# A change to a kernel

A Trainium2 kernel in Tile for eight cores. Each change is traced through the code before it is run; then its result is given, and at the end why.

## The inputs

From the reference program:

~~~python
kernel_name = 'mk_adj_ffn_d1_adj_r2_58db5b'
~~~

The reference program's inputs, by name, type and shape, before any split over the cores:

~~~text
x: bfloat16 [16, 512, 256]
adj: bfloat16 [16, 512, 512]
L0_gnn_W1: bfloat16 [512, 256]
L0_gnn_b1: bfloat16 [512]
L0_gnn_gamma: bfloat16 [512]
L0_gnn_beta: bfloat16 [512]
L0_gnn_W2: bfloat16 [256, 512]
L0_gnn_b2: bfloat16 [256]
L0_ffn_router_w: bfloat16 [256, 4]
L0_ffn_router_b: bfloat16 [4]
L0_ffn_expert_w: bfloat16 [4, 256, 256]
L0_ffn_expert_b: bfloat16 [4, 256]
L0_ffn_out_w: bfloat16 [256, 256]
L0_ffn_out_b: bfloat16 [256]
L0_ffn_norm_w: bfloat16 [256]
~~~

## The kernel

This version passes the check below.

~~~python
import concourse.bass as bass
import concourse.tile as tile
from concourse import mybir
from concourse.replica_groups import get_cc_xor_peer_info
F32 = mybir.dt.float32
BF = mybir.dt.bfloat16
ALU = mybir.AluOpType
ACT = mybir.ActivationFunctionType
AX = mybir.AxisListType
ALL = ("core_a", "core_b", "hbm")
def input_shard_spec():
    return {"x": (ALL, None, None), "adj": (ALL, None, None)}
def kernel(tc, ins, outs):
    nc = tc.nc
    out = outs[0]
    x, adj = ins["x"], ins["adj"]
    v, s, g, pe = nc.vector, nc.scalar, nc.gpsimd, nc.tensor
    with (
        tc.tile_pool(name="const", bufs=1) as cp,
        tc.tile_pool(name="work", bufs=2) as wp,
        tc.tile_pool(name="small", bufs=2) as sp,
        tc.psum_pool(name="ps", bufs=4) as pp,
    ):
        ring = [0]
        def bank(shape, dt=F32):
            return pp.tile(shape, dt, tag=f"b{ring[0]}", name="b")
        xs, adjs = [], []
        for n in range(2):
            xs.append(cp.tile([128, 4, 256], BF, name=f"x{n}"))
            adjs.append(cp.tile([128, 4, 512], BF, name=f"adj{n}"))
        w1 = cp.tile([128, 4, 256], BF, name="w1")
        w2 = cp.tile([128, 2, 512], BF, name="w2")
        ew = cp.tile([128, 2, 4, 256], BF, name="ew")
        ow = cp.tile([128, 2, 256], BF, name="ow")
        rw = cp.tile([128, 2, 4], BF, name="rw")
        b1c = cp.tile([128, 4], BF, name="b1c")
        ebb = cp.tile([128, 4, 256], BF, name="ebb")
        gam = cp.tile([128, 512], BF, name="gam")
        bet = cp.tile([128, 512], BF, name="bet")
        b2b = cp.tile([128, 256], BF, name="b2b")
        rbb = cp.tile([128, 4], BF, name="rbb")
        obb = cp.tile([128, 256], BF, name="obb")
        nwb = cp.tile([128, 256], BF, name="nwb")
        def row(name):
            t = ins[name]
            return t[:].rearrange("(o f) -> o f", o=1).partition_broadcast(128)
        s.preload_act_table_set("silu_and_others")
        warm = cp.tile([128, 512], BF, name="warm")
        v.memset(warm[:], 0.0)
        wps = bank([128, 512])
        for _ in range(11):
            pe.matmul(wps[:], lhsT=warm[:, 0:128], rhs=warm[:], start=True, stop=True)
        adj0 = adj[0].rearrange("(p j) d -> p j d", j=4)
        nc.sync.dma_start(out=xs[0][:], in_=x[0].rearrange("(p j) d -> p j d", j=4))
        for jj in range(2):
            nc.sync.dma_start(out=adjs[0][:, 2 * jj:2 * jj + 2, :], in_=adj0[:, 2 * jj:2 * jj + 2, :])
        nc.sync.dma_start(out=xs[1][:], in_=x[1].rearrange("(p j) d -> p j d", j=4))
        nc.sync.dma_start(out=adjs[1][:], in_=adj[1].rearrange("(p j) d -> p j d", j=4))
        nc.sync.dma_start(out=w1[:], in_=ins["L0_gnn_W1"][:, :].rearrange("(a p) d -> p a d", p=128))
        nc.sync.dma_start(out=w2[:], in_=ins["L0_gnn_W2"][:, :].rearrange("(a p) d -> p a d", p=128))
        nc.sync.dma_start(out=b1c[:], in_=ins["L0_gnn_b1"][:].rearrange("(a p) -> p a", p=128))
        nc.sync.dma_start(out=gam[:], in_=row("L0_gnn_gamma"))
        nc.sync.dma_start(out=bet[:], in_=row("L0_gnn_beta"))
        nc.sync.dma_start(out=b2b[:], in_=row("L0_gnn_b2"))
        nc.sync.dma_start(out=rw[:], in_=ins["L0_ffn_router_w"][:, :].rearrange("(a p) e -> p a e", p=128))
        nc.sync.dma_start(out=rbb[:], in_=row("L0_ffn_router_b"))
        nc.sync.dma_start(out=ebb[:].rearrange("p e h -> p (e h)"),
                          in_=ins["L0_ffn_expert_b"][:, :].rearrange("(o e) h -> o (e h)", o=1).partition_broadcast(128))
        for e in range(4):
            nc.sync.dma_start(out=ew[:, :, e, :], in_=ins["L0_ffn_expert_w"][e].rearrange("(a p) h -> p a h", p=128))
        nc.sync.dma_start(out=ow[:], in_=ins["L0_ffn_out_w"][:, :].rearrange("(a p) h -> p a h", p=128))
        nc.sync.dma_start(out=obb[:], in_=row("L0_ffn_out_b"))
        nc.sync.dma_start(out=nwb[:], in_=row("L0_ffn_norm_w"))
        ident = cp.tile([128, 128], BF, name="ident")
        g.memset(ident[:], 0.0)
        g.affine_select(
            out=ident[:], in_=ident[:], compare_op=ALU.not_equal, fill=1.0, base=0,
            pattern=[[-1, 128]], channel_multiplier=1,
        )
        onec = cp.tile([128, 1], BF, name="onec")
        v.memset(onec[:], 1.0)
        mhalf = cp.tile([128, 4], F32, name="mhalf")
        v.memset(mhalf[:], -0.5)
        thr = cp.tile([128, 4, 4], F32, name="thr")
        v.memset(thr[:], 0.0)
        for i in range(4):
            v.memset(thr[:, i, i:i + 1], 1.0)
            if i:
                v.memset(thr[:, i, 0:i], -1.2e-38)
        def rsqrt(dst, src, eps, floor=0.0, eng=v):
            w = dst.shape[-1]
            t = sp.tile([128, w], F32, name=f"rsq_t{w}")
            eng.tensor_scalar(out=t[:], in0=src, scalar1=floor, scalar2=eps, op0=ALU.max, op1=ALU.add)
            return lambda lo, hi: g.tensor_tensor(out=dst[:, lo:hi], in0=t[:, lo:hi], in1=mhalf[:, lo:hi], op=ALU.pow)
        st_ = [dict(), dict()]
        def adj_h(n):
            hs = wp.tile([128, 4, 512], BF, name="hs")
            for j in range(4):
                v.tensor_scalar(out=hs[:, j, :], in0=adjs[n][:, j, :], scalar1=0.0, scalar2=None, op0=ALU.not_equal)
            ht = wp.tile([128, 4, 512], BF, name="ht")
            tps = []
            for kk in range(2):
                tp = bank([128, 2, 512], BF)
                for k2 in range(2):
                    k = 2 * kk + k2
                    for j in range(4):
                        pe.transpose(out=tp[:, k2, j * 128:(j + 1) * 128], in_=hs[:, j, k * 128:(k + 1) * 128],
                                     identity=ident[:])
                if kk == 0:
                    s.copy(out=ht[:, 0:2, :], in_=tp[:])
                tps.append(tp)
            cps = bank([128, 8])
            for k in range(4):
                for j in range(4):
                    pe.matmul(cps[:, k:k + 1], lhsT=hs[:, j, k * 128:(k + 1) * 128], rhs=onec[:],
                              start=(j == 0), stop=(j == 3))
                pe.matmul(cps[:, 4 + k:5 + k], lhsT=adjs[n][:, 0, k * 128:(k + 1) * 128], rhs=ident[:, 0:1],
                          start=True, stop=True)
            st_[n].update(hs=hs, ht=ht, cps=cps, tp=tps[1])
        def adj_t(n):
            ht, cps = st_[n]["ht"], st_[n]["cps"]
            be = sp.tile([128, 4], F32, name="be")
            wc = sp.tile([128, 4], BF, name="wc")
            v.tensor_copy(out=ht[:, 2:4, :], in_=st_[n]["tp"][:])
            v.tensor_copy(out=wc[:], in_=cps[:, 4:8])
            v.tensor_scalar(out=be[:], in0=cps[:, 0:4], scalar1=1.0, scalar2=None, op0=ALU.max)
            v.reciprocal(out=be[:], in_=be[:])
            st_[n].update(be=be, wc=wc)
        def ln1_stats(n):
            st = sp.tile([128, 4, 6], F32, name="st_a")
            mv = sp.tile([128, 4, 2], F32, name="mv_a")
            rs = sp.tile([128, 4], F32, name="rs_a")
            for j in range(4):
                v.bn_stats(out=st[:, j, :], in_=xs[n][:, j, :])
            for j in range(4):
                v.bn_aggr(out=mv[:, j, :], in_=st[:, j, :])
            rsqrt(rs[:], mv[:, :, 1], 1e-5)(0, 4)
            st_[n].update(mv=mv, rs=rs)
        def ln1_norm(n):
            mv, rs = st_[n]["mv"], st_[n]["rs"]
            xl = wp.tile([128, 4, 256], BF, name="xln")
            for j in range(4):
                v.tensor_scalar(
                    out=xl[:, j, :], in0=xs[n][:, j, :], scalar1=mv[:, j, 0:1], scalar2=rs[:, j:j + 1],
                    op0=ALU.subtract, op1=ALU.mult,
                )
            st_[n].update(xl=xl)
        def deg(n):
            ht, wc = st_[n]["ht"], st_[n]["wc"]
            dps = bank([128, 4])
            for j in range(4):
                for k in range(4):
                    pe.matmul(dps[:, j:j + 1], lhsT=ht[:, k, j * 128:(j + 1) * 128], rhs=wc[:, k:k + 1],
                              start=(k == 0), stop=(k == 3))
            d0 = sp.tile([128, 4], F32, name="d0")
            v.tensor_scalar(out=d0[:], in0=dps[:], scalar1=1.2e-38, scalar2=None, op0=ALU.max)
            v.reciprocal(out=d0[:], in_=d0[:])
            dnc = sp.tile([128, 4], F32, name="dnc")
            v.scalar_tensor_tensor(out=dnc[:], in0=dps[:], scalar=0.0, in1=d0[:], op0=ALU.is_gt, op1=ALU.mult)
            dnh = sp.tile([128, 4], BF, name="dnh")
            v.tensor_copy(out=dnh[:], in_=dnc[:])
            dbp = bank([128, 512])
            for j in range(4):
                pe.matmul(dbp[:, j * 128:(j + 1) * 128], lhsT=dnh[:, j:j + 1].to_broadcast([128, 128]), rhs=ident[:],
                          start=True, stop=True)
            db = wp.tile([128, 512], BF, name="db")
            s.copy(out=db[:], in_=dbp[:])
            st_[n].update(dn=dnc, db=db)
        def xbias(n):
            xbt = wp.tile([128, 4, 256], BF, name="xb")
            for j in range(4):
                g.tensor_tensor(out=xbt[:, j, :], in0=xs[n][:, j, :], in1=b2b[:], op=ALU.add)
                g.tensor_tensor(out=xbt[:, j, :], in0=xbt[:, j, :], in1=st_[n]["xl"][:, j, :], op=ALU.add)
            st_[n].update(xb=xbt)
        def edges(n, src):
            hs, be = st_[n]["hs"], st_[n]["be"]
            ms = wp.tile([128, 4, 256], BF, name="ms")
            for kk in range(2):
                mp = bank([128, 2, 256])
                for k2 in range(2):
                    k = 2 * kk + k2
                    for j in range(4):
                        pe.matmul(mp[:, k2, :], lhsT=hs[:, j, k * 128:(k + 1) * 128], rhs=src[:, j, :],
                                  start=(j == 0), stop=(j == 3))
                for k2 in range(2):
                    k = 2 * kk + k2
                    s.activation(out=ms[:, k, :], in_=mp[:, k2, :], func=ACT.Copy, scale=be[:, k:k + 1])
            return ms
        w1t = cp.tile([128, 2, 512], BF, name="w1t")
        w2t = cp.tile([128, 4, 256], BF, name="w2t")
        bWb = cp.tile([128, 256], F32, name="bWb")
        def weights1():
            tp = bank([128, 2, 512], BF)
            for d in range(2):
                for a in range(4):
                    pe.transpose(out=tp[:, d, a * 128:(a + 1) * 128], in_=w1[:, a, d * 128:(d + 1) * 128],
                                 identity=ident[:])
            s.copy(out=w1t[:], in_=tp[:])
        def weights2():
            w2g = cp.tile([128, 2, 512], F32, name="w2g")
            w2b = cp.tile([128, 2, 512], BF, name="w2b")
            sm = cp.tile([128, 2], F32, name="w2sum")
            bw = cp.tile([128, 2], F32, name="w2bw")
            w2c = cp.tile([128, 2, 512], BF, name="w2c")
            r512 = 512.0 ** 0.5
            for a in range(2):
                v.scalar_tensor_tensor(out=w2g[:, a, :], in0=w2[:, a, :], scalar=r512, in1=gam[:], op0=ALU.mult,
                                       op1=ALU.mult, accum_out=sm[:, a:a + 1])
                v.scalar_tensor_tensor(out=w2b[:, a, :], in0=w2[:, a, :], scalar=1.0, in1=bet[:], op0=ALU.mult,
                                       op1=ALU.mult, accum_out=bw[:, a:a + 1])
            v.tensor_scalar(out=sm[:], in0=sm[:], scalar1=1.0 / 512, scalar2=None, op0=ALU.mult)
            for a in range(2):
                v.tensor_scalar(out=w2c[:, a, :], in0=w2g[:, a, :], scalar1=sm[:, a:a + 1], scalar2=None,
                                op0=ALU.subtract)
            bwh = cp.tile([128, 2], BF, name="w2bwh")
            v.tensor_copy(out=bwh[:], in_=bw[:])
            tp2 = bank([128, 4, 256], BF)
            for h in range(4):
                for a in range(2):
                    pe.transpose(out=tp2[:, h, a * 128:(a + 1) * 128], in_=w2c[:, a, h * 128:(h + 1) * 128],
                                 identity=ident[:])
            s.copy(out=w2t[:], in_=tp2[:])
            bp = bank([128, 256])
            for a in range(2):
                pe.matmul(bp[:, a * 128:(a + 1) * 128], lhsT=bwh[:, a:a + 1].to_broadcast([128, 128]), rhs=ident[:],
                          start=True, stop=True)
            s.copy(out=bWb[:], in_=bp[:])
        def conv1_edges(n):
            st_[n].update(ms=edges(n, st_[n]["xl"]))
        def conv1_nodes(n):
            ht, ms = st_[n]["ht"], st_[n]["ms"]
            tt = wp.tile([128, 2, 512], BF, name="tt")
            for d in range(2):
                tps = bank([128, 512])
                for k in range(4):
                    pe.matmul(tps[:], lhsT=ms[:, k, d * 128:(d + 1) * 128], rhs=ht[:, k, :],
                              start=(k == 0), stop=(k == 3))
                v.tensor_tensor(out=tt[:, d, :], in0=tps[:], in1=st_[n]["db"][:], op=ALU.mult)
            st_[n].update(tt=tt)
        def hidden(n):
            tt = st_[n]["tt"]
            rt = wp.tile([128, 4, 512], BF, name="rt")
            sq = wp.tile([128, 4, 512], BF, name="sq")
            for h in range(4):
                zp = bank([128, 512])
                for d in range(2):
                    pe.matmul(zp[:], lhsT=w1t[:, d, h * 128:(h + 1) * 128], rhs=tt[:, d, :],
                              start=(d == 0), stop=(d == 1))
                s.activation(out=rt[:, h, :], in_=zp[:], func=ACT.Relu, bias=b1c[:, h:h + 1])
                v.tensor_tensor(out=sq[:, h, :], in0=rt[:, h, :], in1=rt[:, h, :], op=ALU.mult)
            stp = bank([128, 8])
            for j in range(4):
                for h in range(4):
                    pe.matmul(stp[:, j:j + 1], lhsT=rt[:, h, j * 128:(j + 1) * 128], rhs=onec[:],
                              start=(h == 0), stop=(h == 3))
            for j in range(4):
                for h in range(4):
                    pe.matmul(stp[:, 4 + j:5 + j], lhsT=sq[:, h, j * 128:(j + 1) * 128], rhs=onec[:],
                              start=(h == 0), stop=(h == 3))
            mu = sp.tile([128, 4], F32, name="mu")
            m2 = sp.tile([128, 4], F32, name="m2")
            v.tensor_copy(out=mu[:], in_=stp[:, 0:4])
            v.scalar_tensor_tensor(out=m2[:], in0=mu[:], scalar=-1.0 / 512, in1=mu[:], op0=ALU.mult, op1=ALU.mult)
            v.tensor_tensor(out=m2[:], in0=stp[:, 4:8], in1=m2[:], op=ALU.add)
            rs = sp.tile([128, 4], F32, name="rsg")
            powr = rsqrt(rs[:], m2[:], 512e-5)
            powr(0, 2)
            powr(2, 4)
            y0 = wp.tile([128, 4, 256], BF, name="y0")
            for jj in range(2):
                yp = bank([128, 2, 256])
                for j2 in range(2):
                    j = 2 * jj + j2
                    for h in range(4):
                        pe.matmul(yp[:, j2, :], lhsT=rt[:, h, j * 128:(j + 1) * 128], rhs=w2t[:, h, :],
                                  start=(h == 0), stop=(h == 3))
                for j2 in range(2):
                    j = 2 * jj + j2
                    v.scalar_tensor_tensor(out=y0[:, j, :], in0=yp[:, j2, :], scalar=rs[:, j:j + 1], in1=bWb[:],
                                           op0=ALU.mult, op1=ALU.add)
            st_[n].update(y0=y0)
        def conv2(n):
            ht = st_[n]["ht"]
            ms = edges(n, st_[n]["y0"])
            x2 = []
            for jj in range(2):
                xj = wp.tile([128, 2, 256], BF, name=f"x2_{jj}")
                op_ = bank([128, 2, 256])
                for j2 in range(2):
                    j = 2 * jj + j2
                    for k in range(4):
                        pe.matmul(op_[:, j2, :], lhsT=ht[:, k, j * 128:(j + 1) * 128], rhs=ms[:, k, :],
                                  start=(k == 0), stop=(k == 3))
                for j2 in range(2):
                    j = 2 * jj + j2
                    v.scalar_tensor_tensor(out=xj[:, j2, :], in0=op_[:, j2, :], scalar=st_[n]["dn"][:, j:j + 1],
                                           in1=st_[n]["xb"][:, j, :], op0=ALU.mult, op1=ALU.add)
                x2.append(xj)
            st_[n].update(x2=x2, xf=[None] * 2, xt=[None] * 2, mk=[None] * 2, res=[None] * 2)
        def route(n, u):
            x2 = st_[n]["x2"][u]
            xf = wp.tile([128, 2, 256], BF, name=f"xf{u}")
            st = sp.tile([128, 2, 6], F32, name=f"st_b{u}")
            mv = sp.tile([128, 2, 2], F32, name=f"mv_b{u}")
            rs = sp.tile([128, 2], F32, name=f"rs_b{u}")
            for j in range(2):
                v.bn_stats(out=st[:, j, :], in_=x2[:, j, :])
                v.bn_aggr(out=mv[:, j, :], in_=st[:, j, :])
            rsqrt(rs[:], mv[:, :, 1], 1e-5)(0, 2)
            for j in range(2):
                v.tensor_scalar(out=xf[:, j, :], in0=x2[:, j, :], scalar1=mv[:, j, 0:1], scalar2=rs[:, j:j + 1],
                                op0=ALU.subtract, op1=ALU.mult)
            tp = bank([128, 2, 256], BF)
            xt = wp.tile([128, 2, 256], BF, name=f"xt{u}")
            for j in range(2):
                for d in range(2):
                    pe.transpose(out=tp[:, d, j * 128:(j + 1) * 128], in_=xf[:, j, d * 128:(d + 1) * 128],
                                 identity=ident[:])
            s.copy(out=xt[:], in_=tp[:])
            lp = bank([128, 2, 4])
            for j in range(2):
                for d in range(2):
                    pe.matmul(lp[:, j, :], lhsT=xt[:, d, j * 128:(j + 1) * 128], rhs=rw[:, d, :],
                              start=(d == 0), stop=(d == 1))
            L = sp.tile([128, 2, 4], F32, name=f"L{u}")
            v.tensor_tensor(out=L[:], in0=lp[:], in1=rbb[:].unsqueeze(1).to_broadcast([128, 2, 4]), op=ALU.add)
            D = sp.tile([128, 2, 4, 4], F32, name=f"D{u}")
            v.tensor_tensor(out=D[:], in0=L[:].unsqueeze(2).to_broadcast([128, 2, 4, 4]),
                            in1=L[:].unsqueeze(3).to_broadcast([128, 2, 4, 4]), op=ALU.subtract)
            v.tensor_tensor(out=D[:], in0=D[:], in1=thr[:].unsqueeze(1).to_broadcast([128, 2, 4, 4]), op=ALU.is_gt)
            rank = sp.tile([128, 2, 4], F32, name=f"rank{u}")
            v.tensor_reduce(out=rank[:], in_=D[:], axis=AX.X, op=ALU.add)
            sl = sp.tile([128, 2, 4], F32, name=f"sl{u}")
            v.scalar_tensor_tensor(out=sl[:], in0=rank[:], scalar=1.5, in1=L[:], op0=ALU.is_lt, op1=ALU.mult)
            S = sp.tile([128, 2], F32, name=f"S{u}")
            v.tensor_reduce(out=S[:], in_=sl[:], axis=AX.X, op=ALU.add)
            th = sp.tile([128, 2, 4], F32, name=f"th{u}")
            v.scalar_tensor_tensor(out=th[:], in0=S[:].unsqueeze(2).to_broadcast([128, 2, 4]), scalar=-0.5, in1=L[:],
                                   op0=ALU.mult, op1=ALU.add)
            sel = sp.tile([128, 2, 4], F32, name=f"sel{u}")
            v.tensor_scalar(out=sel[:], in0=rank[:], scalar1=1.5, scalar2=None, op0=ALU.is_lt)
            s.activation(out=th[:], in_=th[:], func=ACT.Tanh)
            mk = sp.tile([128, 2, 4], BF, name=f"mk{u}")
            v.scalar_tensor_tensor(out=mk[:], in0=th[:], scalar=1.0, in1=sel[:], op0=ALU.add, op1=ALU.mult)
            st_[n]["xf"][u], st_[n]["xt"][u], st_[n]["mk"][u] = xf, xt, mk
        def experts(n, u):
            xt, mk, xf, x2 = (st_[n][k][u] for k in ("xt", "mk", "xf", "x2"))
            shs = []
            for j in range(2):
                sh = wp.tile([128, 4, 256], BF, name=f"sh{u}{j}")
                for ee in range(2):
                    ep = bank([128, 2, 256])
                    pe.matmul(ep[:], lhsT=ident[:], rhs=ebb[:, 2 * ee:2 * ee + 2, :], start=True, stop=False)
                    for d in range(2):
                        pe.matmul(ep[:], lhsT=xt[:, d, j * 128:(j + 1) * 128], rhs=ew[:, d, 2 * ee:2 * ee + 2, :],
                                  start=False, stop=(d == 1))
                    s.activation(out=sh[:, 2 * ee:2 * ee + 2, :], in_=ep[:], func=ACT.Silu)
                shs.append(sh)
            dg = wp.tile([128, 2, 4, 128], BF, name=f"dg{u}")
            v.tensor_tensor(out=dg[:].rearrange("p j e c -> p (j e) c"), in0=ident[:].unsqueeze(1).to_broadcast([128, 8, 128]),
                            in1=mk[:].rearrange("p j e -> p (j e)").unsqueeze(2).to_broadcast([128, 8, 128]), op=ALU.mult)
            cbp = bank([128, 2, 256])
            for j in range(2):
                for hh in range(2):
                    for e in range(4):
                        pe.matmul(cbp[:, hh, j * 128:(j + 1) * 128], lhsT=shs[j][:, e, hh * 128:(hh + 1) * 128],
                                  rhs=dg[:, j, e, :], start=(e == 0), stop=(e == 3))
            cb = wp.tile([128, 2, 256], BF, name=f"cb{u}")
            s.copy(out=cb[:], in_=cbp[:])
            fp = bank([128, 2, 256])
            xo = wp.tile([128, 2, 256], BF, name=f"xo{u}")
            for j in range(2):
                g.tensor_tensor(out=xo[:, j, :], in0=xf[:, j, :], in1=obb[:], op=ALU.add)
            pe.matmul(fp[:], lhsT=ident[:], rhs=xo[:], start=True, stop=False)
            for j in range(2):
                for hh in range(2):
                    pe.matmul(fp[:, j, :], lhsT=cb[:, hh, j * 128:(j + 1) * 128], rhs=ow[:, hh, :],
                              start=False, stop=(hh == 1 and j == 1))
            r_ = wp.tile([128, 2, 256], BF, name=f"res{u}")
            ys = wp.tile([128, 256], BF, name=f"ys{u}")
            yn = wp.tile([128, 2, 256], BF, name=f"yn{u}")
            ss = sp.tile([128, 2], F32, name=f"ss{u}")
            ri = sp.tile([128, 2], F32, name=f"ri{u}")
            for j in range(2):
                s.activation(out=ys[:], in_=fp[:, j, :], func=ACT.Square, accum_out=ss[:, j:j + 1])
            rsqrt(ri[:], ss[:], 256e-6, eng=g)(0, 2)
            for j in range(2):
                v.scalar_tensor_tensor(out=yn[:, j, :], in0=fp[:, j, :], scalar=ri[:, j:j + 1], in1=nwb[:],
                                       op0=ALU.mult, op1=ALU.mult)
                v.tensor_tensor(out=r_[:, j, :], in0=yn[:, j, :], in1=x2[:, j, :], op=ALU.add)
            st_[n]["res"][u] = r_
        recv = cp.tile([128, 4, 7, 512], BF, name="recv")
        Pool, SP = mybir.EngineType.Pool, mybir.EngineType.SP
        with tc.collective(replica_groups=[list(range(8))], shared_outs=[recv[:]], sems=4) as cc:
            byrank = out[:, :, :].rearrange("(q n) (p j) d -> p n q (j d)", n=2, j=4)
            def send(n, units):
                for arm in tc.SwitchCoreId([Pool, SP], n=512):
                    r = arm.logical % 8
                    for jj in units:
                        slot = 2 * n + jj
                        src = st_[n]["res"][jj][:].rearrange("p j d -> p (j d)")
                        cols = slice(512 * jj, 512 * jj + 512)
                        if r == 0:
                            nc.sync.dma_start(out=byrank[:, n, 0, cols], in_=src)
                            inc = 0
                            for q in range(1, 8):
                                inc += get_cc_xor_peer_info(arm.logical % 128 + q, q, node_id_4=arm.node_id_4).peer_dma_mask.bit_count()
                            if slot == 0:
                                cc.wait_entry_barrier(synchronizes=[recv[:]])
                            cc.wait_inc(cc.sems[slot], inc, acquire=[recv[:, slot, :, :]])
                            nc.sync.dma_start(out=byrank[:, n, 1:8, cols], in_=recv[:, slot, :, :])
                        else:
                            info = get_cc_xor_peer_info(arm.logical % 128, r, node_id_4=arm.node_id_4)
                            cc.remote_dma(
                                recv[:, slot, r - 1, :], src, remote_sem=cc.sems[slot],
                                pid=info.peer_pid, routing_id=info.peer_routing_id, dma_engine_mask=info.peer_dma_mask,
                            )
            def on(n, f, *args):
                ring[0] = n
                return f(n, *args)
            E = mybir.EngineType
            with tc.manual_schedule(engines={E.DVE, E.Pool}):
                on(0, ln1_stats)
                on(0, adj_h)
                on(0, ln1_norm)
                on(0, adj_t)
                on(1, ln1_stats)
                on(0, conv1_edges)
                on(1, adj_h)
                on(0, deg)
                ring[0] = 1
                weights1()
                on(1, ln1_norm)
                on(1, adj_t)
                on(0, conv1_nodes)
                on(1, conv1_edges)
                on(1, deg)
                weights2()
                on(1, conv1_nodes)
                on(0, xbias)
                on(1, xbias)
            g.tensor_scalar(out=ow[:], in0=ow[:], scalar1=0.5, scalar2=None, op0=ALU.mult)
            g.tensor_scalar(out=nwb[:], in0=nwb[:], scalar1=16.0, scalar2=None, op0=ALU.mult)
            on(0, hidden)
            on(1, hidden)
            on(0, conv2)
            on(1, conv2)
            on(0, route, 0)
            on(0, route, 1)
            on(1, route, 0)
            on(1, route, 1)
            on(0, experts, 0)
            on(0, experts, 1)
            send(0, (0, 1))
            on(1, experts, 0)
            send(1, (0,))
            on(1, experts, 1)
            send(1, (1,))
~~~

## The check

Each version is built for the chip and then run in the instruction-level simulator with its race detector on. The run must end, and the outputs must be finite and agree with the reference within bounds. A version can fail by a data race, a semaphore race, a deadlock, NaN or inf, wrong values, a read of memory that it has not written, or a refusal by the build. The simulator fills memory that was never written with NaN and refuses most reads of bytes that still belong to an earlier tile. Tile gives a tile its slot at its first write; tiles of one tag take their slots in the order in which the code first writes them, while other ready work may be reordered; a deadlock over slots is found when the kernel is built.

## Change 1, to the kernel above

~~~diff
--- before.py
+++ after.py
@@ -34,7 +34,7 @@
         ow = cp.tile([128, 2, 256], BF, name="ow")
         rw = cp.tile([128, 2, 4], BF, name="rw")
         b1c = cp.tile([128, 4], BF, name="b1c")
-        ebb = cp.tile([128, 4, 256], BF, name="ebb")
+        ew0 = cp.tile([128, 4, 256], BF, name="ew0")
         gam = cp.tile([128, 512], BF, name="gam")
         bet = cp.tile([128, 512], BF, name="bet")
         b2b = cp.tile([128, 256], BF, name="b2b")
@@ -62,15 +62,24 @@
         nc.sync.dma_start(out=gam[:], in_=row("L0_gnn_gamma"))
         nc.sync.dma_start(out=bet[:], in_=row("L0_gnn_beta"))
         nc.sync.dma_start(out=b2b[:], in_=row("L0_gnn_b2"))
-        nc.sync.dma_start(out=rw[:], in_=ins["L0_ffn_router_w"][:, :].rearrange("(a p) e -> p a e", p=128))
-        nc.sync.dma_start(out=rbb[:], in_=row("L0_ffn_router_b"))
-        nc.sync.dma_start(out=ebb[:].rearrange("p e h -> p (e h)"),
-                          in_=ins["L0_ffn_expert_b"][:, :].rearrange("(o e) h -> o (e h)", o=1).partition_broadcast(128))
-        for e in range(4):
-            nc.sync.dma_start(out=ew[:, :, e, :], in_=ins["L0_ffn_expert_w"][e].rearrange("(a p) h -> p a h", p=128))
+        rtw = ins["L0_ffn_router_w"]
+        exw = ins["L0_ffn_expert_w"]
+        nc.sync.dma_start(out=rw[:, 0, :], in_=rtw[0:128, :])
+        nc.sync.dma_start(out=rw[0:127, 1, :], in_=rtw[129:256, :])
+        nc.sync.dma_start(out=rw[127:128, 1, :], in_=ins["L0_ffn_router_b"][:].rearrange("(o e) -> o e", o=1))
+        nc.sync.dma_start(out=rbb[:], in_=rtw[128:129, :].partition_broadcast(128))
+        nc.sync.dma_start(out=ew[:, 0, :, :], in_=exw[:, 0:128, :].rearrange("e p h -> p e h"))
+        nc.sync.dma_start(out=ew[0:127, 1, :, :], in_=exw[:, 129:256, :].rearrange("e p h -> p e h"))
+        nc.sync.dma_start(out=ew[127:128, 1, :, :], in_=ins["L0_ffn_expert_b"][:, :].rearrange("(o e) h -> o e h", o=1))
+        nc.sync.dma_start(out=ew0[:], in_=exw[:, 128:129, :].rearrange("e o h -> o e h").partition_broadcast(128))
         nc.sync.dma_start(out=ow[:], in_=ins["L0_ffn_out_w"][:, :].rearrange("(a p) h -> p a h", p=128))
         nc.sync.dma_start(out=obb[:], in_=row("L0_ffn_out_b"))
         nc.sync.dma_start(out=nwb[:], in_=row("L0_ffn_norm_w"))
+        xfs = []
+        for i in range(5):
+            t = cp.tile([128, 2, 258], BF, name=f"xf_{i}")
+            v.memset(t[:, :, 256:257], 1.0)
+            xfs.append(t)
         ident = cp.tile([128, 128], BF, name="ident")
         g.memset(ident[:], 0.0)
         g.affine_select(
@@ -87,12 +96,15 @@
             v.memset(thr[:, i, i:i + 1], 1.0)
             if i:
                 v.memset(thr[:, i, 0:i], -1.2e-38)
-        def rsqrt(dst, src, eps, floor=0.0, eng=v):
+        def rsqrt(dst, src, arg, eps, op0=ALU.max, eng=v):
             w = dst.shape[-1]
             t = sp.tile([128, w], F32, name=f"rsq_t{w}")
-            eng.tensor_scalar(out=t[:], in0=src, scalar1=floor, scalar2=eps, op0=ALU.max, op1=ALU.add)
+            eng.tensor_scalar(out=t[:], in0=src, scalar1=arg, scalar2=eps, op0=op0, op1=ALU.add)
             return lambda lo, hi: g.tensor_tensor(out=dst[:, lo:hi], in0=t[:, lo:hi], in1=mhalf[:, lo:hi], op=ALU.pow)
         st_ = [dict(), dict()]
+        def on(n, f, *args):
+            ring[0] = n
+            return f(n, *args)
         def adj_h(n):
             hs = wp.tile([128, 4, 512], BF, name="hs")
             for j in range(4):
@@ -134,7 +146,7 @@
                 v.bn_stats(out=st[:, j, :], in_=xs[n][:, j, :])
             for j in range(4):
                 v.bn_aggr(out=mv[:, j, :], in_=st[:, j, :])
-            rsqrt(rs[:], mv[:, :, 1], 1e-5)(0, 4)
+            rsqrt(rs[:], mv[:, :, 1], 0.0, 1e-5)(0, 4)
             st_[n].update(mv=mv, rs=rs)
         def ln1_norm(n):
             mv, rs = st_[n]["mv"], st_[n]["rs"]
@@ -206,6 +218,8 @@
             for a in range(2):
                 v.scalar_tensor_tensor(out=w2g[:, a, :], in0=w2[:, a, :], scalar=r512, in1=gam[:], op0=ALU.mult,
                                        op1=ALU.mult, accum_out=sm[:, a:a + 1])
+            on(0, conv1_nodes)
+            for a in range(2):
                 v.scalar_tensor_tensor(out=w2b[:, a, :], in0=w2[:, a, :], scalar=1.0, in1=bet[:], op0=ALU.mult,
                                        op1=ALU.mult, accum_out=bw[:, a:a + 1])
             v.tensor_scalar(out=sm[:], in0=sm[:], scalar1=1.0 / 512, scalar2=None, op0=ALU.mult)
@@ -214,6 +228,9 @@
                                 op0=ALU.subtract)
             bwh = cp.tile([128, 2], BF, name="w2bwh")
             v.tensor_copy(out=bwh[:], in_=bw[:])
+            st_[0].update(w2c=w2c, bwh=bwh)
+        def weights3():
+            w2c, bwh = st_[0]["w2c"], st_[0]["bwh"]
             tp2 = bank([128, 4, 256], BF)
             for h in range(4):
                 for a in range(2):
@@ -263,7 +280,7 @@
             v.scalar_tensor_tensor(out=m2[:], in0=mu[:], scalar=-1.0 / 512, in1=mu[:], op0=ALU.mult, op1=ALU.mult)
             v.tensor_tensor(out=m2[:], in0=stp[:, 4:8], in1=m2[:], op=ALU.add)
             rs = sp.tile([128, 4], F32, name="rsg")
-            powr = rsqrt(rs[:], m2[:], 512e-5)
+            powr = rsqrt(rs[:], m2[:], 0.0, 512e-5)
             powr(0, 2)
             powr(2, 4)
             y0 = wp.tile([128, 4, 256], BF, name="y0")
@@ -296,128 +313,151 @@
                     v.scalar_tensor_tensor(out=xj[:, j2, :], in0=op_[:, j2, :], scalar=st_[n]["dn"][:, j:j + 1],
                                            in1=st_[n]["xb"][:, j, :], op0=ALU.mult, op1=ALU.add)
                 x2.append(xj)
-            st_[n].update(x2=x2, xf=[None] * 2, xt=[None] * 2, mk=[None] * 2, res=[None] * 2)
+            st_[n].update(x2=x2)
+        class Unit:
+            def __init__(self, i, n, chunks, res, off):
+                self.i, self.n, self.chunks, self.nj, self.res, self.off = i, n, chunks, len(chunks), res, off
+                self.t = f"u{i}"
+            def x2(self, j):
+                c = self.chunks[j]
+                return st_[self.n]["x2"][c // 2][:, c % 2, :]
         def route(n, u):
-            x2 = st_[n]["x2"][u]
-            xf = wp.tile([128, 2, 256], BF, name=f"xf{u}")
-            st = sp.tile([128, 2, 6], F32, name=f"st_b{u}")
-            mv = sp.tile([128, 2, 2], F32, name=f"mv_b{u}")
-            rs = sp.tile([128, 2], F32, name=f"rs_b{u}")
-            for j in range(2):
-                v.bn_stats(out=st[:, j, :], in_=x2[:, j, :])
+            nj, t = u.nj, u.t
+            xf = xfs[u.i]
+            u.xf = xf
+            st = sp.tile([128, nj, 6], F32, name=f"st_b{t}")
+            mv = sp.tile([128, nj, 2], F32, name=f"mv_b{t}")
+            rs = sp.tile([128, nj], F32, name=f"rs_b{t}")
+            for j in range(nj):
+                v.bn_stats(out=st[:, j, :], in_=u.x2(j))
+            for j in range(nj):
                 v.bn_aggr(out=mv[:, j, :], in_=st[:, j, :])
-            rsqrt(rs[:], mv[:, :, 1], 1e-5)(0, 2)
-            for j in range(2):
-                v.tensor_scalar(out=xf[:, j, :], in0=x2[:, j, :], scalar1=mv[:, j, 0:1], scalar2=rs[:, j:j + 1],
+            rsqrt(rs[:], mv[:, :, 1], 0.0, 1e-5)(0, nj)
+            for j in range(nj):
+                v.tensor_scalar(out=xf[:, j, 0:256], in0=u.x2(j), scalar1=mv[:, j, 0:1], scalar2=rs[:, j:j + 1],
                                 op0=ALU.subtract, op1=ALU.mult)
-            tp = bank([128, 2, 256], BF)
-            xt = wp.tile([128, 2, 256], BF, name=f"xt{u}")
-            for j in range(2):
+            tp = bank([128, 2, nj * 128], BF)
+            xt = wp.tile([128, 2, nj * 128], BF, name=f"xt{t}")
+            for j in range(nj):
                 for d in range(2):
-                    pe.transpose(out=tp[:, d, j * 128:(j + 1) * 128], in_=xf[:, j, d * 128:(d + 1) * 128],
+                    pe.transpose(out=tp[:, d, j * 128:(j + 1) * 128], in_=xf[:, j, d * 129:d * 129 + 128],
                                  identity=ident[:])
             s.copy(out=xt[:], in_=tp[:])
-            lp = bank([128, 2, 4])
-            for j in range(2):
+            u.xt = xt
+            lp = bank([128, nj, 8])
+            for j in range(nj):
                 for d in range(2):
-                    pe.matmul(lp[:, j, :], lhsT=xt[:, d, j * 128:(j + 1) * 128], rhs=rw[:, d, :],
+                    pe.matmul(lp[:, j, :], lhsT=xt[:, d, j * 128:(j + 1) * 128], rhs=rw2[:, d, :],
                               start=(d == 0), stop=(d == 1))
-            L = sp.tile([128, 2, 4], F32, name=f"L{u}")
-            v.tensor_tensor(out=L[:], in0=lp[:], in1=rbb[:].unsqueeze(1).to_broadcast([128, 2, 4]), op=ALU.add)
-            D = sp.tile([128, 2, 4, 4], F32, name=f"D{u}")
-            v.tensor_tensor(out=D[:], in0=L[:].unsqueeze(2).to_broadcast([128, 2, 4, 4]),
-                            in1=L[:].unsqueeze(3).to_broadcast([128, 2, 4, 4]), op=ALU.subtract)
-            v.tensor_tensor(out=D[:], in0=D[:], in1=thr[:].unsqueeze(1).to_broadcast([128, 2, 4, 4]), op=ALU.is_gt)
-            rank = sp.tile([128, 2, 4], F32, name=f"rank{u}")
+            L = sp.tile([128, nj, 4], F32, name=f"L{t}")
+            llo = sp.tile([128, nj, 4], F32, name=f"llo{t}")
+            v.tensor_copy(out=llo[:], in_=lp[:, :, 4:8])
+            v.tensor_tensor(out=L[:], in0=lp[:, :, 0:4], in1=llo[:], op=ALU.add)
+            D = sp.tile([128, nj, 4, 4], F32, name=f"D{t}")
+            v.tensor_tensor(out=D[:], in0=L[:].unsqueeze(2).to_broadcast([128, nj, 4, 4]),
+                            in1=L[:].unsqueeze(3).to_broadcast([128, nj, 4, 4]), op=ALU.subtract)
+            v.tensor_tensor(out=D[:], in0=D[:], in1=thr[:].unsqueeze(1).to_broadcast([128, nj, 4, 4]), op=ALU.is_gt)
+            rank = sp.tile([128, nj, 4], F32, name=f"rank{t}")
             v.tensor_reduce(out=rank[:], in_=D[:], axis=AX.X, op=ALU.add)
-            sl = sp.tile([128, 2, 4], F32, name=f"sl{u}")
+            sl = sp.tile([128, nj, 4], F32, name=f"sl{t}")
             v.scalar_tensor_tensor(out=sl[:], in0=rank[:], scalar=1.5, in1=L[:], op0=ALU.is_lt, op1=ALU.mult)
-            S = sp.tile([128, 2], F32, name=f"S{u}")
+            S = sp.tile([128, nj], F32, name=f"S{t}")
             v.tensor_reduce(out=S[:], in_=sl[:], axis=AX.X, op=ALU.add)
-            th = sp.tile([128, 2, 4], F32, name=f"th{u}")
-            v.scalar_tensor_tensor(out=th[:], in0=S[:].unsqueeze(2).to_broadcast([128, 2, 4]), scalar=-0.5, in1=L[:],
+            th = sp.tile([128, nj, 4], F32, name=f"th{t}")
+            v.scalar_tensor_tensor(out=th[:], in0=S[:].unsqueeze(2).to_broadcast([128, nj, 4]), scalar=-0.5, in1=L[:],
                                    op0=ALU.mult, op1=ALU.add)
-            sel = sp.tile([128, 2, 4], F32, name=f"sel{u}")
+            sel = sp.tile([128, nj, 4], F32, name=f"sel{t}")
             v.tensor_scalar(out=sel[:], in0=rank[:], scalar1=1.5, scalar2=None, op0=ALU.is_lt)
             s.activation(out=th[:], in_=th[:], func=ACT.Tanh)
-            mk = sp.tile([128, 2, 4], BF, name=f"mk{u}")
+            mk = sp.tile([128, nj, 4], BF, name=f"mk{t}")
             v.scalar_tensor_tensor(out=mk[:], in0=th[:], scalar=1.0, in1=sel[:], op0=ALU.add, op1=ALU.mult)
-            st_[n]["xf"][u], st_[n]["xt"][u], st_[n]["mk"][u] = xf, xt, mk
+            dg = wp.tile([128, nj, 4, 128], BF, name=f"dg{t}")
+            v.tensor_tensor(out=dg[:].rearrange("p j e c -> p (j e) c"),
+                            in0=ident[:].unsqueeze(1).to_broadcast([128, 4 * nj, 128]),
+                            in1=mk[:].rearrange("p j e -> p (j e)").unsqueeze(2).to_broadcast([128, 4 * nj, 128]),
+                            op=ALU.mult)
+            u.dg = dg
+            xo = wp.tile([128, nj, 256], BF, name=f"xo{t}")
+            for j in range(nj):
+                g.tensor_tensor(out=xo[:, j, :], in0=xf[:, j, 0:256], in1=obb[:], op=ALU.add)
+            u.xo = xo
         def experts(n, u):
-            xt, mk, xf, x2 = (st_[n][k][u] for k in ("xt", "mk", "xf", "x2"))
+            nj, t, xt = u.nj, u.t, u.xt
             shs = []
-            for j in range(2):
-                sh = wp.tile([128, 4, 256], BF, name=f"sh{u}{j}")
+            for j in range(nj):
+                sh = wp.tile([128, 4, 256], BF, name=f"sh{t}{j}")
                 for ee in range(2):
                     ep = bank([128, 2, 256])
-                    pe.matmul(ep[:], lhsT=ident[:], rhs=ebb[:, 2 * ee:2 * ee + 2, :], start=True, stop=False)
                     for d in range(2):
                         pe.matmul(ep[:], lhsT=xt[:, d, j * 128:(j + 1) * 128], rhs=ew[:, d, 2 * ee:2 * ee + 2, :],
-                                  start=False, stop=(d == 1))
+                                  start=(d == 0), stop=(d == 1))
                     s.activation(out=sh[:, 2 * ee:2 * ee + 2, :], in_=ep[:], func=ACT.Silu)
                 shs.append(sh)
-            dg = wp.tile([128, 2, 4, 128], BF, name=f"dg{u}")
-            v.tensor_tensor(out=dg[:].rearrange("p j e c -> p (j e) c"), in0=ident[:].unsqueeze(1).to_broadcast([128, 8, 128]),
-                            in1=mk[:].rearrange("p j e -> p (j e)").unsqueeze(2).to_broadcast([128, 8, 128]), op=ALU.mult)
-            cbp = bank([128, 2, 256])
-            for j in range(2):
+            cbp = bank([128, 2, nj * 128])
+            for j in range(nj):
                 for hh in range(2):
                     for e in range(4):
                         pe.matmul(cbp[:, hh, j * 128:(j + 1) * 128], lhsT=shs[j][:, e, hh * 128:(hh + 1) * 128],
-                                  rhs=dg[:, j, e, :], start=(e == 0), stop=(e == 3))
-            cb = wp.tile([128, 2, 256], BF, name=f"cb{u}")
-            s.copy(out=cb[:], in_=cbp[:])
-            fp = bank([128, 2, 256])
-            xo = wp.tile([128, 2, 256], BF, name=f"xo{u}")
-            for j in range(2):
-                g.tensor_tensor(out=xo[:, j, :], in0=xf[:, j, :], in1=obb[:], op=ALU.add)
-            pe.matmul(fp[:], lhsT=ident[:], rhs=xo[:], start=True, stop=False)
-            for j in range(2):
+                                  rhs=u.dg[:, j, e, :], start=(e == 0), stop=(e == 3))
+            cb = wp.tile([128, 2, nj * 128], BF, name=f"cb{t}")
+            s.activation(out=cb[:], in_=cbp[:], func=ACT.Copy, scale=0.5)
+            fp = bank([128, nj, 256])
+            pe.matmul(fp[:], lhsT=ident[:], rhs=u.xo[:], start=True, stop=False)
+            for j in range(nj):
                 for hh in range(2):
                     pe.matmul(fp[:, j, :], lhsT=cb[:, hh, j * 128:(j + 1) * 128], rhs=ow[:, hh, :],
-                              start=False, stop=(hh == 1 and j == 1))
-            r_ = wp.tile([128, 2, 256], BF, name=f"res{u}")
-            ys = wp.tile([128, 256], BF, name=f"ys{u}")
-            yn = wp.tile([128, 2, 256], BF, name=f"yn{u}")
-            ss = sp.tile([128, 2], F32, name=f"ss{u}")
-            ri = sp.tile([128, 2], F32, name=f"ri{u}")
-            for j in range(2):
+                              start=False, stop=(hh == 1 and j == nj - 1))
+            ys = wp.tile([128, 256], BF, name=f"ys{t}")
+            yn = wp.tile([128, nj, 256], BF, name=f"yn{t}")
+            ss = sp.tile([128, nj], F32, name=f"ss{t}")
+            ri = sp.tile([128, nj], F32, name=f"ri{t}")
+            for j in range(nj):
                 s.activation(out=ys[:], in_=fp[:, j, :], func=ACT.Square, accum_out=ss[:, j:j + 1])
-            rsqrt(ri[:], ss[:], 256e-6, eng=g)(0, 2)
-            for j in range(2):
+            rsqrt(ri[:], ss[:], 1.0 / 256, 1e-6, op0=ALU.mult, eng=g)(0, nj)
+            for j in range(nj):
                 v.scalar_tensor_tensor(out=yn[:, j, :], in0=fp[:, j, :], scalar=ri[:, j:j + 1], in1=nwb[:],
                                        op0=ALU.mult, op1=ALU.mult)
-                v.tensor_tensor(out=r_[:, j, :], in0=yn[:, j, :], in1=x2[:, j, :], op=ALU.add)
-            st_[n]["res"][u] = r_
-        recv = cp.tile([128, 4, 7, 512], BF, name="recv")
+                v.tensor_tensor(out=u.res[:, u.off + j, :], in0=yn[:, j, :], in1=u.x2(j), op=ALU.add)
+        rw2 = cp.tile([128, 2, 8], BF, name="rw2")
+        def weights4():
+            rwf = cp.tile([128, 2, 4], F32, name="rwf")
+            g.tensor_copy(out=rwf[:], in_=rw[:])
+            g.tensor_tensor(out=rwf[:, 0, :], in0=rwf[:, 0, :], in1=rbb[:], op=ALU.subtract)
+            g.tensor_tensor(out=rwf[0:127, 1, :], in0=rwf[0:127, 1, :], in1=rbb[0:127, :], op=ALU.subtract)
+            g.tensor_copy(out=rw2[:, :, 0:4], in_=rwf[:])
+            g.tensor_tensor(out=rw2[:, :, 4:8], in0=rwf[:], in1=rw2[:, :, 0:4], op=ALU.subtract)
+            for e in range(4):
+                g.tensor_tensor(out=ew[:, 0, e, :], in0=ew[:, 0, e, :], in1=ew0[:, e, :], op=ALU.subtract)
+                g.tensor_tensor(out=ew[0:127, 1, e, :], in0=ew[0:127, 1, e, :], in1=ew0[0:127, e, :], op=ALU.subtract)
+        pieces = [(0, 0, 4), (1, 0, 2), (1, 2, 1), (1, 3, 1)]
+        ress = [cp.tile([128, k, 256], BF, name=f"res{i}") for i, (_, _, k) in enumerate(pieces)]
+        recvs = [cp.tile([128, 7, k * 256], BF, name=f"recv{i}") for i, (_, _, k) in enumerate(pieces)]
+        units = [Unit(0, 0, (0, 1), ress[0], 0), Unit(1, 0, (2, 3), ress[0], 2), Unit(2, 1, (0, 1), ress[1], 0),
+                 Unit(3, 1, (2,), ress[2], 0), Unit(4, 1, (3,), ress[3], 0)]
         Pool, SP = mybir.EngineType.Pool, mybir.EngineType.SP
-        with tc.collective(replica_groups=[list(range(8))], shared_outs=[recv[:]], sems=4) as cc:
+        with tc.collective(replica_groups=[list(range(8))], shared_outs=[r_[:] for r_ in recvs], sems=4) as cc:
             byrank = out[:, :, :].rearrange("(q n) (p j) d -> p n q (j d)", n=2, j=4)
-            def send(n, units):
+            def send(i):
+                n, c0, k = pieces[i]
+                src = ress[i][:].rearrange("p j d -> p (j d)")
+                cols = slice(256 * c0, 256 * (c0 + k))
                 for arm in tc.SwitchCoreId([Pool, SP], n=512):
                     r = arm.logical % 8
-                    for jj in units:
-                        slot = 2 * n + jj
-                        src = st_[n]["res"][jj][:].rearrange("p j d -> p (j d)")
-                        cols = slice(512 * jj, 512 * jj + 512)
-                        if r == 0:
-                            nc.sync.dma_start(out=byrank[:, n, 0, cols], in_=src)
-                            inc = 0
-                            for q in range(1, 8):
-                                inc += get_cc_xor_peer_info(arm.logical % 128 + q, q, node_id_4=arm.node_id_4).peer_dma_mask.bit_count()
-                            if slot == 0:
-                                cc.wait_entry_barrier(synchronizes=[recv[:]])
-                            cc.wait_inc(cc.sems[slot], inc, acquire=[recv[:, slot, :, :]])
-                            nc.sync.dma_start(out=byrank[:, n, 1:8, cols], in_=recv[:, slot, :, :])
-                        else:
-                            info = get_cc_xor_peer_info(arm.logical % 128, r, node_id_4=arm.node_id_4)
-                            cc.remote_dma(
-                                recv[:, slot, r - 1, :], src, remote_sem=cc.sems[slot],
-                                pid=info.peer_pid, routing_id=info.peer_routing_id, dma_engine_mask=info.peer_dma_mask,
-                            )
-            def on(n, f, *args):
-                ring[0] = n
-                return f(n, *args)
+                    if r == 0:
+                        nc.sync.dma_start(out=byrank[:, n, 0, cols], in_=src)
+                        inc = 0
+                        for q in range(1, 8):
+                            inc += get_cc_xor_peer_info(arm.logical % 128 + q, q, node_id_4=arm.node_id_4).peer_dma_mask.bit_count()
+                        if i == 0:
+                            cc.wait_entry_barrier(synchronizes=[r_[:] for r_ in recvs])
+                        cc.wait_inc(cc.sems[i], inc, acquire=[recvs[i][:]])
+                        nc.sync.dma_start(out=byrank[:, n, 1:8, cols], in_=recvs[i][:])
+                    else:
+                        info = get_cc_xor_peer_info(arm.logical % 128, r, node_id_4=arm.node_id_4)
+                        cc.remote_dma(
+                            recvs[i][:, r - 1, :], src, remote_sem=cc.sems[i],
+                            pid=info.peer_pid, routing_id=info.peer_routing_id, dma_engine_mask=info.peer_dma_mask,
+                        )
             E = mybir.EngineType
             with tc.manual_schedule(engines={E.DVE, E.Pool}):
                 on(0, ln1_stats)
@@ -432,27 +472,30 @@
                 weights1()
                 on(1, ln1_norm)
                 on(1, adj_t)
-                on(0, conv1_nodes)
+                weights2()
                 on(1, conv1_edges)
                 on(1, deg)
-                weights2()
                 on(1, conv1_nodes)
                 on(0, xbias)
                 on(1, xbias)
-            g.tensor_scalar(out=ow[:], in0=ow[:], scalar1=0.5, scalar2=None, op0=ALU.mult)
-            g.tensor_scalar(out=nwb[:], in0=nwb[:], scalar1=16.0, scalar2=None, op0=ALU.mult)
+                weights4()
+            ring[0] = 0
+            weights3()
             on(0, hidden)
             on(1, hidden)
             on(0, conv2)
             on(1, conv2)
-            on(0, route, 0)
-            on(0, route, 1)
-            on(1, route, 0)
-            on(1, route, 1)
-            on(0, experts, 0)
-            on(0, experts, 1)
-            send(0, (0, 1))
-            on(1, experts, 0)
-            send(1, (0,))
-            on(1, experts, 1)
-            send(1, (1,))
+            on(0, route, units[0])
+            on(0, route, units[1])
+            on(1, route, units[2])
+            on(0, experts, units[0])
+            on(0, experts, units[1])
+            on(1, route, units[3])
+            on(1, route, units[4])
+            send(0)
+            on(1, experts, units[2])
+            send(1)
+            on(1, experts, units[3])
+            send(2)
+            on(1, experts, units[4])
+            send(3)
~~~

### Trace

1. The hunks, in order.
 - `ebb` becomes `ew0` (same bytes).
 - The router and expert loads omit weight row 128. They place the bias at partition 127 of half 1, and row 128 goes to `rbb` and `ew0`.
 - Five `xfs` tiles [128,2,258] are added, with column 256 set to 1.0.
 - `rsqrt` takes `arg` and `op0`, and `on` moves up.
 - `weights2` calls `conv1_nodes` for 0 in its middle, and its PE part becomes `weights3`.
 - A `Unit` class replaces the (n,u) indexing: five units, with tags suffixed `u0`..`u4`.
 - `route` uses `rw2` (8 columns) and builds `dg` and `xo`.
 - `experts` drops the bias matmul and scales `cb` by 0.5.
 - `weights4` subtracts row 128.
 - `recv` and `res` are split into four `recvs` and four `ress`, and `send` takes a piece index.
 - The tail order changes, and the scalings of `ow` and `nwb` go.

2. Is dropping feature 128 algebraically sound? `route` subtracts the mean over 256 features, so the normalized features sum to zero, up to rounding. Then feature 128 is minus the sum of the others, and sum x_i W_i equals the sum over i≠128 of x_i(W_i − W_128). `in_=xf[:, j, d * 129:d * 129 + 128]` reads 0:128 for d=0 and 129:257 for d=1. That is 127 features plus the ones column 256, which meets the bias at row 127. `weights4` subtracts on `[0:127]` only in half 1, so the bias row stays whole. The identity holds.

3. Who writes column 256 before the read? `v.memset(t[:, :, 256:257], 1.0)` does, for each of the five tiles. Columns 0:256 come from the `tensor_scalar` per chunk. Column 257 is never read. The operand starts at byte 258, a multiple of the 2-byte element, which is the alignment that the Trainium skill's SBUF page asks for.

4. Are `rw`, `ew`, `rw2` fully written? `rw[:,0,:]`, `rw[0:127,1,:]` and `rw[127:128,1,:]` cover everything, and `ew` is likewise covered. `rw2` columns 0:4 hold the rounded difference and 4:8 the remainder. `rwf` comes from the full `rw`. `llo` copies the low logits to SBUF before the add, so that add has only one PSUM input. All Pool operands are in SBUF. Nothing is left unwritten.

5. Do the scale factors agree? Formerly `ow` times 0.5; now `scale=0.5` on `cb`. Formerly (ss+256e-6)^-0.5 times 16; now (ss/256+1e-6)^-0.5. The two are equal. The values stand up to bf16 rounding of the differences; the router keeps a low part as well.

6. PSUM: does `ep` start correctly without the bias matmul? `start=(d == 0)` clears the bank's `has_written` bits and overwrites, and d=1 adds. In `lp` each column group finishes before the next starts, j=0 then j=1. `fp` starts with one identity matmul over nj·256 columns, at most 512, and the rest only add. The last stop is at j=nj−1. Every bank tile is at most 2 KiB: `lp` 64 bytes, `tp` 1 KiB, `ep` 2 KiB.

7. Can the slots of tags `b0` and `b1` cycle with the fixed DVE order? On `b0`: warm, three of `adj_h`, two of `edges`, two of `deg`, two of `conv1_nodes`. With four slots, the second `edges` tile waits for the first transpose tile, released by ACT. `dps` waits for `tps[1]`, released by `adj_t(0)`, which is earlier on DVE than `deg(0)`. The two `conv1_nodes` tiles wait for the `edges` tiles, released by ACT. On `b1`, the second `edges` tile waits for `adj_t(1)`, earlier on DVE than the nested `conv1_nodes(0)`, and that needs only core-0 data already issued. No cycle appears.

8. Sends. Piece 0 covers columns 0:1024, piece 1 0:512, piece 2 512:768, piece 3 768:1024. `recvs[i][:, r - 1, :]` and `src` are both [128, 256k]. Units 0 and 1 write `ress[0]` at 0 and 2, both before `send(0)`. Each piece has its own semaphore of `sems=4`, and the barrier at `i == 0` names all four `recvs`. Each wait is still met by its own seven senders.

9. Space: does the growth matter? Tags of the units were shared between n=0 and n=1; now five units each hold their own in a pool with `bufs=2`. Bytes per partition in `work`, one slot each:
 - common: hs 4096, ht 4096, xln 2048, db 1024, xb 2048, ms 2048, tt 2048, rt 4096, sq 4096, y0 2048, x2 2048, which is 29,696;
 - a two-chunk unit: xt 1024, dg 2048, xo 1024, sh 4096, cb 1024, ys 512, yn 1024, which is 10,752, three times 32,256;
 - a one-chunk unit: 512+1024+512+2048+512+512+512 = 5,632, twice 11,264.
 The sum is 73,216, and with two slots 146,432.

10. `const`: xs 4096, adjs 8192, w1 2048, w2 2048, ew 4096, ow 1024, ew0 2048, gam and bet 2048, b2b, obb and nwb 1536, warm 1024, xfs 5160, ident 256, w1t 2048, w2t 2048, bWb 1024, w2g 4096, w2b 2048, w2c 2048, ress 4096, recvs 28,672. That gives 79,656 before the little tiles. With `work` it is 226,088 bytes, and `small` adds a few KiB.

11. What is the limit? The Trainium skill's SBUF page gives 224 KiB active per partition and about 208 KiB usable after the descriptor scratch, so about 212,800 bytes. The total is above it by about 13,000 bytes before `small`. The earlier version: common 29,696 plus 2×12,800 is 55,296, doubled 110,592, with `const` near 70 KB about 181 KB, which fits. Could a tag with one tile take only one slot? All the unit tags (43,520 bytes) occur once, so then about 43 KB would come off and it would fit. The code says `bufs=2` for the pool, and a tag is given its `bufs` slots; nothing printed trims that.

12. Weighing: the algebra, PSUM starts, slot order and sends all close. The riskiest new access is the ones column read at 129:257, closed by the memset. The space sum is the one check that does not close. With two slots per tag it exceeds the usable partition, a certain refusal before any run. The doubt is whether single-use tags reserve both slots. The forecast is a refusal by the build for space, with real room for a pass.

Verdict before the run: the build refuses it (chance of passing: 45 in 100).

### Result

The version was refused by the build.

~~~text
ValueError: Not enough space for pool "work" with 143 kb per partition, max_allocated=0 in MemoryType.SB. There was 129.5625 kb per partition left
Pool allocated at kernel.py:27
~~~

## Trying a fix

Steps 9 to 11 found this fault: step 9's 146,432 bytes are the message's 143 kb for "work", and 129.5625 kb is what `const` leaves. The unit tags hold one tile each, so a pool with `bufs=1` supplies all that their seven lines need.

~~~diff
--- before.py
+++ after.py
@@ -19,4 +19,5 @@
         tc.tile_pool(name="const", bufs=1) as cp,
         tc.tile_pool(name="work", bufs=2) as wp,
+        tc.tile_pool(name="unit", bufs=1) as up,
         tc.tile_pool(name="small", bufs=2) as sp,
         tc.psum_pool(name="ps", bufs=4) as pp,
@@ -338,5 +339,5 @@
                                 op0=ALU.subtract, op1=ALU.mult)
             tp = bank([128, 2, nj * 128], BF)
-            xt = wp.tile([128, 2, nj * 128], BF, name=f"xt{t}")
+            xt = up.tile([128, 2, nj * 128], BF, name=f"xt{t}")
             for j in range(nj):
                 for d in range(2):
@@ -372,5 +373,5 @@
             mk = sp.tile([128, nj, 4], BF, name=f"mk{t}")
             v.scalar_tensor_tensor(out=mk[:], in0=th[:], scalar=1.0, in1=sel[:], op0=ALU.add, op1=ALU.mult)
-            dg = wp.tile([128, nj, 4, 128], BF, name=f"dg{t}")
+            dg = up.tile([128, nj, 4, 128], BF, name=f"dg{t}")
             v.tensor_tensor(out=dg[:].rearrange("p j e c -> p (j e) c"),
                             in0=ident[:].unsqueeze(1).to_broadcast([128, 4 * nj, 128]),
@@ -378,5 +379,5 @@
                             op=ALU.mult)
             u.dg = dg
-            xo = wp.tile([128, nj, 256], BF, name=f"xo{t}")
+            xo = up.tile([128, nj, 256], BF, name=f"xo{t}")
             for j in range(nj):
                 g.tensor_tensor(out=xo[:, j, :], in0=xf[:, j, 0:256], in1=obb[:], op=ALU.add)
@@ -386,5 +387,5 @@
             shs = []
             for j in range(nj):
-                sh = wp.tile([128, 4, 256], BF, name=f"sh{t}{j}")
+                sh = up.tile([128, 4, 256], BF, name=f"sh{t}{j}")
                 for ee in range(2):
                     ep = bank([128, 2, 256])
@@ -400,5 +401,5 @@
                         pe.matmul(cbp[:, hh, j * 128:(j + 1) * 128], lhsT=shs[j][:, e, hh * 128:(hh + 1) * 128],
                                   rhs=u.dg[:, j, e, :], start=(e == 0), stop=(e == 3))
-            cb = wp.tile([128, 2, nj * 128], BF, name=f"cb{t}")
+            cb = up.tile([128, 2, nj * 128], BF, name=f"cb{t}")
             s.activation(out=cb[:], in_=cbp[:], func=ACT.Copy, scale=0.5)
             fp = bank([128, nj, 256])
@@ -408,6 +409,6 @@
                     pe.matmul(fp[:, j, :], lhsT=cb[:, hh, j * 128:(j + 1) * 128], rhs=ow[:, hh, :],
                               start=False, stop=(hh == 1 and j == nj - 1))
-            ys = wp.tile([128, 256], BF, name=f"ys{t}")
-            yn = wp.tile([128, nj, 256], BF, name=f"yn{t}")
+            ys = up.tile([128, 256], BF, name=f"ys{t}")
+            yn = up.tile([128, nj, 256], BF, name=f"yn{t}")
             ss = sp.tile([128, nj], F32, name=f"ss{t}")
             ri = sp.tile([128, nj], F32, name=f"ri{t}")
~~~

`work` falls to 59,392 bytes and `unit` takes 43,520, together 102,912 of the 132,672 bytes left. `small` needs about 6,400 more, so the pools fit. No unit tag is written by a second tile, so one slot adds no wait. What remains is a fault that the refusal hid: bf16 rounding of the weight differences, the order of PSUM slots, or the four receive buffers. Chance of passing: 83 in 100.

The patched version passed the check.

The run confirms that the pools fit and that the values, the slot order and the race detector raise nothing further; the patched version was not run on a chip. The patch cures the fault for the check. It keeps every part of the change and gives up only the second slots, which no tile used. The seven moved lines were tested together, so none is proven necessary alone.

## Why change 1 failed

The rule is that a tag reserves all its slots, here its pool's `bufs`, whether or not a second tile ever takes one; the message's figure for the pool shows it. Before the change the per-unit names carried `u` but not `n`, so n=0 and n=1 shared each tag and both slots were used. `work` then needed 110,592 bytes, which fitted.

On a chip. The build refuses this version, so no program exists and nothing reaches a chip.

The trace in hindsight. The forecast of a refusal for space was right, and steps 9 to 11 decided it. The result settles the doubt of step 11, "Could a tag with one tile take only one slot?": it takes two, since otherwise the pool would have needed 102,912 bytes and fitted. In step 7 the words "core-0 data" are false: the nested `conv1_nodes` works on n=0, the first graph of each core. The conclusion of no cycle stands, and the patched version passed with that order unchanged.

To carry over. When a change gives each work unit its own tile tags in a pool with `bufs=2`, multiply every new tag by its number of slots (here the pool's `bufs`), even if it is used once, add the pool's other tags and the other pools, and compare the sum with the partition's space left after the constants.
